# A change to a kernel

A Trainium2 kernel in raw Bass. Each change is traced through the code before it is run; then its result is given, and at the end why.

## The kernel

This version passes the check below. Parts that the changes do not touch are left out, as marked.

~~~python
from contextlib import ExitStack
import numpy as np
import concourse.bass as bass
from concourse import mybir
F32 = mybir.dt.float32
BF16 = mybir.dt.bfloat16
U8 = mybir.dt.uint8
U32 = mybir.dt.uint32
I32 = mybir.dt.int32
ALU = mybir.AluOpType
ACT = mybir.ActivationFunctionType
AX = mybir.AxisListType
P = 128
B, S, D = 16, 256, 128
T = B * S // P
QT = S // P
NK, C = 1601, 96
KT = -(-NK // P)
TAIL = NK - (KT - 1) * P
H0, DH0, TOPK = 4, 32, 32
NST, L = 64, S
H1, DH1 = 16, 8
E = 8
CAP = B * S // E
HID = 4 * D
SLOTS = T + E - 1
ROW = 2 * D + 4
EPS = 1e-5
BIG = 1e30
GONE = -3e38
GT = 4
NG = T // GT
PICK = 51
PIECES = [(c, min(PICK, NK - c)) for c in range(0, NK, PICK)]
# ... lines 35 to 41 left out
class Steps:
    def __init__(self, eng, sem):
        self.eng, self.sem, self.n = eng, sem, 0
    def add(self, ins):
        ins.then_inc(self.sem, 1)
        self.n += 1
        return ins
# ... lines 49 to 51 left out
    def link(self, ins):
        self.add(ins)
        self.after()
        return ins
    def restart(self):
        self.after()
        self.eng.sem_clear(self.sem)
        self.n = 0
def setup_phase(nc, a, k):
    with ExitStack() as ctx:
        def sb(name, shape, dt=F32):
            return ctx.enter_context(nc.sbuf_tensor(name, shape, dt))
        sems = []
        def sem(name):
            sems.append(ctx.enter_context(nc.semaphore(name)))
            return sems[-1]
# ... lines 68 to 96 left out
        modg = sb("modg", [P, 1])
# ... lines 98 to 104 stand in the diff
        dt_done, args_done, sins_done, mags_done = sem("dt_done"), sem("args_done"), sem("sins_done"), sem("mags_done")
# ... lines 106 to 113 left out
        def _(sp):
            for dst, src in ((wq[:, :], a["L0_xattn_Wq"]), (wk[:, :], a["L0_xattn_Wk"]), (wv[:, :], a["L0_xattn_Wv"]),
# ... lines 116 to 118 left out
                sp.dma_start(dst, src).then_inc(in_w, 16)
            for n, name in enumerate(("A_re", "A_im", "C_re", "C_im")):
                for c in range(2):
                    sp.dma_start(par_d[:, n, c, :], a["L0_xattn_" + name]).then_inc(in_par, 16)
            sp.dma_start(X[:, :, :], a["x"].rearrange("b (h p) d -> p (b h) d", p=P)).then_inc(in_x, 16)
# ... lines 124 to 140 left out
        def _(pool):
            g = nc.gpsimd
            st = Steps(pool, pool_step)
            for dst, name in ((gin, "L0_xattn_g_norm_in"), (bin_, "L0_xattn_b_norm_in"), (dt_b, "L0_xattn_log_dt")):
                pool.dma_start(dst[:, :], a[name].partition_broadcast(P)).then_inc(in_row, 16)
            pool.dma_start(modg[:, :], a["L0_xattn_mod_gate"].partition_broadcast(P)).then_inc(in_row, 16)
            for i, name in enumerate(("g_xattn", "g_ffn")):
                pool.dma_start(gates[:, 2 * i:2 * i + 2], a[name].partition_broadcast(P)).then_inc(in_row, 16)
            pool.dma_start(dskip[:, :], a["L0_xattn_D_skip"].unsqueeze(1)).then_inc(in_row, 16)
            for i, name in enumerate(("in", "out")):
                pool.dma_start(k.WVF[C:C + 1, 2 * D * i:2 * D * i + 2 * D],
                               a["L0_xattn_b_film_" + name].unsqueeze(0)).then_inc(in_row, 16)
# ... lines 153 to 345 left out
        with nc.Block() as clearing:
            @clearing.gpsimd
            def _(pool):
                for used in sems:
                    pool.sem_clear(used)
def attention0_phase(nc, a, k):
    NS = QT * H0
    with ExitStack() as ctx:
        def sb(name, shape, dt=F32):
            return ctx.enter_context(nc.sbuf_tensor(name, shape, dt))
        def sem(name):
            return ctx.enter_context(nc.semaphore(name))
        ctxn = [sb(f"ctxn{i}", [P, KT, C]) for i in range(2)]
        ctxT = [sb(f"ctxT{i}", [C + 2, NK]) for i in range(2)]
        xn = [sb(f"xn{i}", [P, QT, D]) for i in range(2)]
        xT = sb("xT", [P, S])
        qT = [sb(f"qT{i}", [C + 1, H0, S]) for i in range(2)]
        sc = [sb(f"sc{i}", [P, NK]) for i in range(4)]
        pr = [sb(f"pr{i}", [P, NK]) for i in range(NS)]
        prT = sb("prT", [P, KT, P])
        diag = [sb(f"diag{i}", [P, P]) for i in range(NS)]
        top = sb("top", [P, 4, TOPK])
# ... lines 368 to 376 stand in the diff
        uT = sb("uT", [C + 1, P])
        fs = sb("fs", [P, 4 * D])
        kf = sb("kf", [P, NK])
        kpart = sb("kpart", [P, NK], BF16)
# ... lines 381 to 385 left out
        dps = ctx.enter_context(nc.psum_tensor("dps", [P, 512], F32))
        X0, XF, ident = k.X0, k.XF, k.ident
        ctx_in = [sem(f"ctx_in{i}") for i in range(2)]
# ... lines 389 to 401 stand in the diff
        PER = 17
        def prep_jobs(b, what):
            n = {"ctx": 4, "x": 1, "q": 2, "k": 4, "v": 4}[what]
            if first_batch(b):
                lo = {"ctx": 0, "x": 4, "q": 5, "k": 10, "v": 18}[what]
                return lo, lo + n
            lo = {"ctx": -3, "x": -11, "q": -10, "k": 9, "v": 18}[what]
            if isinstance(b, int) and b == 1 and what in ("x", "q"):
                lo += 1
            if isinstance(b, int) and b == B - 1:
                lo -= {"k": 3, "v": 7}.get(what, 0)
            return PER * b + lo, PER * b + lo + n
        def film_job(tile, b, last=False):
            return PER * b + ((10 if last else 13) if tile else 5)
# ... lines 416 to 422 stand in the diff
            step(0, 0, 1, True, False)
# ... lines 424 to 428 left out
        def _(sp):
            def load(b, par):
# ... lines 431 to 439 left out
                sp.dma_start(ctxT[par][C:C + 1, :], k.maskrow[bass.ds(b, 1), :]).then_inc(ctx_in[par], 16)
            def step(b, par, visit, first, last):
                if not last:
                    load(b + 1, 1 - par)
                for n in range(3):
                    sp.wait_ge(kparts_ready, 3 * b + n + 1)
                    sp.dma_start(k.keys[bass.ds(b, 1), n, :, :].rearrange("o p c -> (o p) c"),
                                 kpart[:, :]).then_inc(kparts_saved, 16)
                sp.wait_ge(misc_out, prep_jobs(b, "v")[1])
                sp.dma_start(k.values[bass.ds(b, 1), :, :].rearrange("o p c -> (o p) c"),
                             vs[:, :, :].rearrange("p n d -> p (n d)")).then_inc(vs_saved, 16)
# ... lines 451 to 453 left out
            sp.wait_ge(kparts_saved, 16 * 3 * B)
            sp.wait_ge(vs_saved, 16 * B)
        @block.gpsimd
        def _(pool):
# ... lines 458 to 467 left out
            def copy_x(b, par):
                st.link(g.tensor_copy(xn[par][:, :, :], X0[:, bass.ds(b * QT, QT), :]))
                pool.sem_inc(xn_ready, 1)
            def make_diag(b, s, first):
                pool.wait_ge(rden_ready, NS * b + s + 1)
# ... lines 473 to 479 stand in the diff
                st.link(g.tensor_tensor(x, x, fs[:, 0:D], ALU.mult))
                st.link(g.tensor_tensor(x, x, fs[:, D:2 * D], ALU.add))
# ... lines 482 to 513 stand in the diff
                film(T - QT + n, LAST_FILMS + n)
            pool.wait_ge(film_saved, 16 * T)
        @block.tensor
        def _(pe):
            t = nc.tensor
            def misc_job(job):
                if not (isinstance(job, int) and job == 0):
                    pe.wait_ge(misc_out, job)
# ... lines 522 to 556 left out
            def scores_of(b, par, s, j):
                if s == 0:
                    pe.wait_ge(misc_out, prep_jobs(b, "q" if first_batch(b) else "ctx")[1])
                if not (isinstance(j, int) and j == 0):
                    pe.wait_ge(scores_out, j)
                q = qT[par][:, s % H0, (s // H0) * P:(s // H0) * P + P]
                for c, n in CHUNKS:
                    ins = t.matmul(scores[:, c:c + n], q, ctxT[par][0:C + 1, c:c + n], start=True, stop=True)
# ... lines 565 to 571 stand in the diff
                for g in groups:
                    if not (isinstance(tile, int) and tile == 0 and g < 2):
                        pe.wait_ge(tps_out, TPG * tile + g - 1)
                    for kt in range(4 * g, min(4 * g + 4, KT)):
                        for h in range(H0):
                            ins = t.matmul(tps[g % 2][0:kn(kt), (kt % 4) * P:(kt % 4) * P + P],
                                           pr[s0 + h][:, kt * P:kt * P + kn(kt)], diag[s0 + h][:, :],
                                           start=(h == 0), stop=(h == H0 - 1))
                    ins.then_inc(tps_ready, 1)
            def times_ctx(tile, par):
                pe.wait_ge(tps_out, TPG * tile + TPG)
# ... lines 583 to 588 left out
                misc_job(job)
                t.matmul(misc[:, :], uT[:, :], k.WVF[:, :], start=True, stop=True).then_inc(misc_ready, 1)
# ... lines 591 to 597 stand in the diff
            prep_queries(0, 0)
            scores_of(0, 0, 0, 0)
            scores_of(0, 0, 1, 1)
            def step(b, par, visit, first, last):
                for s in range(NS):
                    if not (first and s == 0):
                        count_doubts((s - 1) % NS, NS * b + s - 1)
                    if s < NS - 2:
                        scores_of(b, par, s + 2, NS * b + s + 2)
                    elif not last:
                        scores_of(b + 1, 1 - par, s + 2 - NS, NS * b + s + 2)
# ... lines 609 to 634 left out
        def _(act):
            s_ = nc.scalar
            def misc_job(job):
                act.wait_ge(misc_ready, job + 1)
            def prep_ctx(b, par, groups):
                for g in groups:
                    c, n = CHUNKS[g]
                    misc_job(prep_jobs(b, "ctx")[0] + g)
                    s_.copy(ctxT[par][0:C, c:c + n], misc[0:C, 0:n]).then_inc(misc_out, 1)
            def prep_queries(b, par):
                job = prep_jobs(b, "x")[0]
                misc_job(job)
                s_.copy(xT[:, :], misc[:, 0:S]).then_inc(misc_out, 1)
                for g in range(2):
                    misc_job(job + 1 + g)
                    s_.copy(qT[par][0:C, 2 * g:2 * g + 2, :].rearrange("p h q -> p (h q)"),
                            misc[0:C, :]).then_inc(misc_out, 1)
            def prep_keys(b, groups):
                if groups[0] == 0 and not first_batch(b):
                    act.wait_ge(kparts_ready, 3 * b)
                for g in groups:
                    c, n = CHUNKS[g]
                    misc_job(prep_jobs(b, "k")[0] + g)
                    s_.activation(kf[:, c:c + n], misc[:, 0:n], ACT.Identity, bias=k.bk1[:, 0:1]).then_inc(misc_out, 1)
            def prep_values(b, groups):
                if groups[0] == 0 and not first_batch(b):
                    act.wait_ge(vs_saved, 16 * b)
                for g in groups:
                    misc_job(prep_jobs(b, "v")[0] + g)
                    n = min(4, KT - 4 * g)
                    rows_ = P if g < 3 else TAIL
                    s_.copy(vs[0:rows_, 4 * g:4 * g + n, :].rearrange("p n d -> p (n d)"),
                            misc[0:rows_, 0:n * P]).then_inc(misc_out, 1)
# ... lines 668 to 682 stand in the diff
                if groups[0] == 0 and not (isinstance(tile, int) and tile == 0):
                    act.wait_ge(ups_ready, tile)
                for g in groups:
                    act.wait_ge(tps_ready, TPG * tile + g + 1)
                    n = min(4, KT - 4 * g)
                    rows_ = P if g < 3 else TAIL
                    s_.copy(prT[0:rows_, 4 * g:4 * g + n, :].rearrange("p n q -> p (n q)"),
                            tps[g % 2][0:rows_, 0:n * P]).then_inc(tps_out, 1)
            def context_out(tile):
                act.wait_ge(ups_ready, tile + 1)
                if not (isinstance(tile, int) and tile == 0):
                    act.wait_ge(film_used, tile)
                s_.copy(uT[0:C, :], ups[0:C, 0:P]).then_inc(ups_out, 1)
            def film(tile, job):
                misc_job(job)
                if not (isinstance(tile, int) and tile == 0):
                    act.wait_ge(film_saved, 16 * tile)
                s_.copy(fs[:, :], misc[:, :]).then_inc(misc_out, 1)
# ... lines 701 to 704 left out
            def step(b, par, visit, first, last):
                for s in range(NS):
# ... lines 707 to 713 stand in the diff
                        probs_out(QT * b - 1, GROUPS[s])
                    if s == 3 and not first:
                        context_out(QT * b - 1)
                    if s - H0 in GROUPS:
                        probs_out(QT * b, GROUPS[s - H0])
                    if s == 7:
                        context_out(QT * b)
                    if s in (0, 4) and not first:
                        film(QT * b - (QT if s == 0 else 1), film_job(s // H0, b, last))
# ... lines 723 to 727 left out
                        prep_values(b, HALVES[s - 6])
# ... lines 729 to 736 stand in the diff
                    context_out(T - 1)
                film(T - QT + n, LAST_FILMS + n)
        @block.vector
# ... lines 740 to 769 stand in the diff
                    yield
            def step(b, par, visit, first, last):
# ... lines 772 to 776 left out
                for s in range(NS):
                    j = NS * b + s
                    if last and s == NS - 1:
                        ahead = iter(())
                    else:
                        dve.wait_ge(scores_out, j + 2)
                        dve.sem_inc(slot_begun, 1)
                        ahead = pieces_of(s + 1)
                    def link(ins):
                        st.add(ins)
                        done = st.n
                        for _ in range(2):
                            next(ahead, None)
                        dve.wait_ge(dve_step, done)
                    tp = top[:, s % 4, :]
# ... lines 792 to 823 stand in the diff
        toep = [ctx.enter_context(nc.sbuf_tensor(f"toep{i}", [P, CH, L], F32)) for i in range(2)]
        xc = [ctx.enter_context(nc.sbuf_tensor(f"xc{i}", [P, QT, CH, B], F32)) for i in range(2)]
        cv = [ctx.enter_context(nc.psum_tensor(f"cv{i}", [P, QT * CH * B], F32)) for i in range(2)]
        toep_in = [ctx.enter_context(nc.semaphore(f"toep_in{i}")) for i in range(2)]
        xc_ready, conv_done, conv_out, film_in, pool_passed = (
            ctx.enter_context(nc.semaphore(n)) for n in ("xc_ready", "conv_done", "conv_out", "film_in", "xc_passed"))
        XF, Y = k.XF, k.Y
        taps = bass.AP(k.kernpad.tensor, 1, [[1, P], [3 * P, D], [1, L]])
        flip = ctx.enter_context(nc.sbuf_tensor("flip", [P, P], F32))
        flip_ready, flipped, flip_out, flip_step = (ctx.enter_context(nc.semaphore(n)) for n in
# ... lines 834 to 844 left out
        def _(sp):
            def step(c, par, i, first):
                if not first:
                    sp.wait_ge(conv_done, c - 1)
                sp.dma_start(toep[par][:, :, :], taps[:, bass.ds(c * CH, CH), :]).then_inc(toep_in[par], 16)
# ... lines 850 to 853 left out
        def _(pool):
# ... lines 855 to 860 left out
            def step(c, par, i, first):
                if not first:
                    pool.wait_ge(conv_done, c - 1)
                pool.sem_inc(pool_passed, 1)
                nc.gpsimd.tensor_copy(xc[par][:, :, :, :], by_channel(XF, c)).then_inc(xc_ready, 1)
            walk(pool, step)
        @block.tensor
        def _(pe):
            pe.wait_ge(flip_ready, 1)
            for g in range(NG):
# ... lines 871 to 888 left out
        def _(act):
            for g in range(NG):
                act.wait_ge(flipped, g + 1)
                nc.scalar.copy(group(XF, g).rearrange("p j d -> p (j d)"), cv[g % 2][:, :]).then_inc(flip_out, 1)
# ... lines 893 to 897 left out
class GroupNorm:
    def __init__(self, nc, ctx, name):
# ... lines 900 to 904 left out
        self.var_ready = ctx.enter_context(nc.semaphore(name + "_var_ready"))
        self.rstd_ready = ctx.enter_context(nc.semaphore(name + "_rstd_ready"))
# ... lines 907 to 933 left out
def ffn0_phase(nc, a, k):
    with ExitStack() as ctx:
        def sb(name, shape, dt=F32):
            return ctx.enter_context(nc.sbuf_tensor(name, shape, dt))
        def sem(name):
            return ctx.enter_context(nc.semaphore(name))
# ... lines 940 to 945 left out
        tp = ctx.enter_context(nc.psum_tensor("f_tp", [P, 512], F32))
        hp = [ctx.enter_context(nc.psum_tensor(f"f_hp{i}", [P, 512], F32)) for i in range(2)]
        op = [ctx.enter_context(nc.psum_tensor(f"f_op{i}", [P, GT, D], F32)) for i in range(2)]
        X, X0, Y, FO, ident = k.X, k.X0, k.Y, k.FO, k.ident
        n_in, n_out = GroupNorm(nc, ctx, "n_in"), GroupNorm(nc, ctx, "n_out")
        rows_in, hn_ready, tp_ready, hT_ready = sem("rows_in"), sem("hn_ready"), sem("tp_ready"), sem("hT_ready")
        hid_ready, gelu_done, out_ready, out_read, dve_step = (sem("hid_ready"), sem("gelu_done"), sem("out_ready"),
# ... lines 953 to 1033 left out
def mixture0_phase(nc, a, k):
    with ExitStack() as ctx:
        def sb(name, shape, dt=F32):
            return ctx.enter_context(nc.sbuf_tensor(name, shape, dt))
        def sem(name):
            return ctx.enter_context(nc.semaphore(name))
        def ps(name, shape):
            return ctx.enter_context(nc.psum_tensor(name, shape, F32))
# ... lines 1042 to 1049 left out
        prior = [sb(f"m_prior{i}", [P, GT + 1, E], BF16) for i in range(2)]
# ... lines 1051 to 1053 left out
        before, all1 = sb("m_before", [P, P], BF16), sb("m_all1", [P, P], BF16)
        tp, small = ps("m_tp", [P, 512]), ps("m_small", [P, 512])
        wp, bp = ps("m_wp", [P, 512]), ps("m_bp", [P, GT, D])
        ep = [ps(f"m_ep{i}", [P, 4, D]) for i in range(4)]
        X, ident = k.X, k.ident
# ... lines 1059 to 1061 left out
        centred, exp_done, oh_ready, loc_ready, wt_ready, wp_ready, wtT_ready, bias_ready = (
            sem("m_centred"), sem("m_exp_done"), sem("m_oh_ready"), sem("m_loc_ready"), sem("m_wt_ready"),
            sem("m_wp_ready"), sem("m_wtT_ready"), sem("m_bias_ready"))
        exp_ready, exp_read, group_done, dve_step = (sem("m_experts_ready"), sem("m_experts_read"), sem("m_group_done"),
# ... lines 1066 to 1142 left out
        def _(pe):
# ... lines 1144 to 1152 left out
            def bias(g, par, started):
# ... lines 1154 to 1186 left out
        def _(act):
            def bias(g):
# ... lines 1189 to 1201 left out
def queries_phase(nc, a, k):
    with ExitStack() as ctx:
        def sb(name, shape, dt=F32):
            return ctx.enter_context(nc.sbuf_tensor(name, shape, dt))
        def sem(name):
            return ctx.enter_context(nc.semaphore(name))
# ... lines 1208 to 1211 left out
        tp = [ctx.enter_context(nc.psum_tensor(f"q_tp{i}", [P, 512], F32)) for i in range(2)]
        qp = [ctx.enter_context(nc.psum_tensor(f"q_qp{i}", [P, 512], F32)) for i in range(2)]
        X, ident = k.X, k.ident
# ... lines 1215 to 1217 left out
        parts_ready, dve_step = sem("q_parts_ready"), sem("q_dve_step")
# ... lines 1219 to 1257 left out
        def _(act):
            def step(g, par, first):
# ... lines 1260 to 1262 left out
                nc.scalar.activation(qf[par][:, :], qp[par][:, :], ACT.Identity, bias=k.bq1[:, 0:1],
                                     scale=DH1 ** -0.5).then_inc(qf_ready, 1)
# ... lines 1265 to 1275 left out
def attention1_phase(nc, a, k):
# ... lines 1277 to 1279 left out
    HG = H1 // 4
# ... lines 1281 to 1286 left out
    with ExitStack() as ctx:
        def sb(name, shape, dt=F32):
            return ctx.enter_context(nc.sbuf_tensor(name, shape, dt))
        def sem(name):
            return ctx.enter_context(nc.semaphore(name))
# ... lines 1292 to 1308 left out
        X, ident = k.X, k.ident
# ... lines 1310 to 1315 left out
        pe_passed, pool_passed, ks_ready = sem("a_pe_passed"), sem("a_pool_passed"), sem("ks_ready")
        ao_ready, aoT_ready, dve_step, pool_step = sem("ao_ready"), sem("aoT_ready"), sem("a_dve_step"), sem("a_pool_step")
# ... lines 1318 to 1332 left out
        def walk(eng, do):
            count = [0]
# ... lines 1335 to 1340 left out
            def batch(b, par, visits, first, follow):
                count[0] = 0
                for g in range(HG):
                    mg = (g + 1) % HG
                    ahead = 1 if g < HG - 1 else 2
# ... lines 1346 to 1427 left out
        def _(sp):
            kall = k.keys.rearrange("b n (pr o d) c -> b o n d pr c", o=2, d=DH1)
            qall = k.queries.rearrange("n (pr o d) c -> o n d pr c", o=2, d=DH1)
            def load(b, par, g, started):
                if started:
                    sp.wait_ge(pv_done, KT * (HG * (b - 2) + g + 1))
                pr = slice(2 * g, 2 * g + 2)
# ... lines 1435 to 1565 left out
        def _(dve):
# ... lines 1567 to 1574 left out
            def maxima(b, par, visit, h, q, c, opens, job, buf):
                dve.wait_ge(work_ready, job + 1)
                both = buf[:, :].rearrange("p (i w) -> p i w", i=2)[:, :, 0:WIN]
                v.tensor_reduce(mx4[:, q, h:h + 2, c], both, AX.X, ALU.max).then_inc(work_read, 1)
                maxima.last = job
            def split_maxima(b):
                dve.wait_ge(work_read, maxima.last + 1)
                st.link(v.tensor_reduce(mneg[:, :, :], mx4[:, :, :, :], AX.X, ALU.max, negate=True))
                rest = mneg[:, :, :].rearrange("p q (h o) -> p q o h", o=2)
# ... lines 1584 to 1608 left out
            def output(b, job, buf):
                dve.wait_ge(work_ready, job + 1)
                x = X[:, bass.ds(QT * b, QT), :].rearrange("p q d -> p (q d)")
# ... lines 1612 to 1614 left out
            do.maxima, do.guard, do.split_maxima = maxima, guard, split_maxima
            do.result, do.turn, do.output = result, turn, output
# ... lines 1617 to 1623 stand in the diff
        def sem(name):
            return ctx.enter_context(nc.semaphore(name))
        def ps(name, shape=(P, 512)):
            return ctx.enter_context(nc.psum_tensor(name, list(shape), F32))
# ... lines 1628 to 1645 left out
        before, all1 = sb("e_before", [P, P], BF16), sb("e_all1", [P, P], BF16)
# ... lines 1647 to 1660 left out
        tp = [ps(f"e_tp{i}") for i in range(2)]
# ... lines 1662 to 1664 left out
        X, ident = k.X, k.ident
# ... lines 1666 to 1674 left out
        x_in = [sem(f"e_x_in{i}") for i in range(XB)]
        xt_ready, xT_ready, h_ready, hr_ready = sem("e_xt_ready"), sem("e_xT_ready"), sem("e_h_ready"), sem("e_hr_ready")
        ht_ready, hrT_ready, y_ready, o_ready = (sem("e_ht_ready"), sem("e_hrT_ready"), sem("e_y_ready"),
                                                 sem("e_o_ready"))
# ... lines 1679 to 1686 stand in the diff
                sp.dma_start(dst, src).then_inc(bias_in, 16)
# ... lines 1688 to 1698 left out
            sp.dma_start(b2p[:, :, :], k.b2p).then_inc(halves_in, 16)
# ... lines 1700 to 1706 stand in the diff
            g_ = nc.gpsimd
# ... lines 1708 to 1711 left out
            st.add(g_.iota(slots[:, :], [[1, SLOTS]], base=0, channel_multiplier=0, allow_small_or_imprecise_dtypes=True))
# ... lines 1713 to 1715 left out
            st.add(g_.affine_select(out=before[:, :], in_=all1[:, :], compare_op=ALU.is_gt, fill=0.0, base=0,
# ... lines 1717 to 1729 left out
            for whole, parts in ((b1, b1h), (b2, b2h)):
                for n in range(3):
                    st.link(g_.tensor_copy(parts[n][:, :], whole[:, :]))
                    if n < 2:
                        st.link(g_.tensor_tensor(whole[:, :], whole[:, :], parts[n][:, :], ALU.subtract))
# ... lines 1735 to 1737 left out
            for j in range(T):
                g_.indirect_dma_start(out=k.sorted[:, :], out_offset=bass.IndirectOffsetOnAxis(posi[:, j:j + 1], 0),
# ... lines 1740 to 1753 stand in the diff
            st = Steps(dve, dve_step)
            for j in range(T):
                st.add(v.bn_stats(stats[:, j, :], X[:, j, :]))
# ... lines 1757 to 1800 left out
            st.link(v.tensor_tensor(past[:, :, :], over(slots[:, :], E), rows(ends[:, :], SLOTS), ALU.is_ge))
            st.link(v.tensor_reduce(who[:, :], past[:, :, :], AX.X, ALU.add))
# ... lines 1803 to 1808 left out
                v.tensor_copy(hrT[s % 2][:, :, :], ht[s % 2][:, :, :]).then_inc(hrT_ready, 1)
# ... lines 1810 to 1820 stand in the diff
            finish(SLOTS - 1)
        @block.tensor
        def _(pe):
            t = nc.tensor
            pe.wait_ge(w_in, 16 * 4)
            def begin(g):
# ... lines 1827 to 1829 left out
                for j in range(GT):
                    ins = t.transpose(tp[g % 2][:, j * P:j * P + P], R[:, GT * g + j, 0:D], ident[:, :])
# ... lines 1832 to 1850 left out
                     ).then_inc(loc_ready, 1)
# ... lines 1852 to 1858 stand in the diff
            def first(s, e):
# ... lines 1860 to 1862 left out
                t.matmul(hp[s % 2][:, :], xT[s % 2][:, :], w1[:, bass.ds(e, 1), :].rearrange("p o h -> p (o h)"),
                         start=True, stop=False)
                t.matmul(hp[s % 2][:, :], one3[:, :], b1p[:, bass.ds(e, 1), :].rearrange("p o h -> p (o h)"),
# ... lines 1866 to 1898 left out
        def _(act):
            s_ = nc.scalar
            for g in range(NG):
# ... lines 1902 to 1904 left out
                s_.copy(hT[g % 2][:, :], tp[g % 2][:, :]).then_inc(hT_ready, 1)
            def turned(s):
# ... lines 1907 to 1909 left out
                s_.copy(xT[s % 2][:, :], tp[s % 2][:, 0:P]).then_inc(xT_ready, 1)
            turned(0)
            turned(1)
            for s in range(SLOTS):
# ... lines 1914 to 1916 left out
                s_.activation(hr[s % 2][:, :], hp[s % 2][:, :], ACT.Relu).then_inc(hr_ready, 1)
                if s + 2 < SLOTS:
# ... lines 1919 to 1921 left out
def flamingo_kernel(nc, a, out):
    with ExitStack() as ctx:
        k = Kept()
        ctx.enter_context(nc.allow_non_contiguous_dma(reason="hidden biases, a few KB, laid out by channel"))
        def sb(name, shape, dt=F32):
            return ctx.enter_context(nc.sbuf_tensor(name, shape, dt))
# ... lines 1928 to 1933 stand in the diff
        k.mhalf = sb("mhalf", [P, T])
# ... lines 1935 to 1946 left out
        with ExitStack() as layer0:
            def sb0(name, shape, dt=F32):
                return layer0.enter_context(nc.sbuf_tensor(name, shape, dt))
# ... lines 1950 to 1962 left out
            with ExitStack() as attn0:
                def sba(name, shape, dt=F32):
                    return attn0.enter_context(nc.sbuf_tensor(name, shape, dt))
                k.X0 = sba("X0", [P, T, D])
                k.XF = sba("XF", [P, T, D])
                with ExitStack() as folded:
                    def sbf(name, shape, dt=F32):
                        return folded.enter_context(nc.sbuf_tensor(name, shape, dt))
# ... lines 1971 to 2003 left out
~~~

## The check

Each version is built for the chip and then run in the instruction-level simulator with its race detector on. The run must end, and the outputs must be finite and agree with the reference within bounds. A version can fail by a data race, a semaphore race, a deadlock, NaN or inf, wrong values, a read of memory that it has not written, or a refusal by the build. The simulator fills memory that was never written with NaN and refuses most reads of bytes that still belong to an earlier tile.

## Change 1, to the kernel above

~~~diff
--- before.py
+++ after.py
@@ -98,7 +98,7 @@
         gin, bin_ = sb("gin", [P, D]), sb("bin", [P, D])
         ps = [ctx.enter_context(nc.psum_tensor(f"ps_s{i}", [P, 512], F32)) for i in range(8)]
         X, X0, XF, ident = k.X, k.X0, k.XF, k.ident
-        in_w, in_par, in_x, in_row = sem("in_w"), sem("in_par"), sem("in_x"), sem("in_row")
+        in_w, in_par, in_x, in_row = sem("in_w"), sem("in_par"), sem("in_x"), k.in_row
         in_mask, in_g = sem("in_mask"), sem("in_g")
         consts, pool_step, dve_step = sem("consts"), sem("pool_step"), sem("dve_step")
         tr_done, tr_out, wfold, table_k = sem("tr_done"), sem("tr_out"), sem("wfold"), sem("table_k")
@@ -368,9 +368,10 @@
         etop = sb("etop", [P, 2, TOPK])
         cand = [sb(f"cand{i}", [P, len(PIECES), 8]) for i in range(2)]
         cleft = sb("cleft", [P, len(PIECES), 8])
-        rest = sb("rest", [P, 2])
+        count = sb("count", [P, 2])
         doubt = sb("doubt", [P, 2])
-        doubts = sb("doubts", [1, 1], mybir.dt.int32)
+        doubts = sb("doubts", [1, 2], I32)
+        cut, cutoff = sb("cut", [P, NS]), sb("cutoff", [P, NS])
         onecol = sb("onecol", [P, 1])
         negm, den = sb("negm", [P, NS]), sb("den", [P, NS])
         rden = sb("rden", [P, NS])
@@ -389,13 +390,14 @@
         ready, xn_ready = sem("ready"), sem("xn_ready")
         scores_ready, scores_out = sem("scores_ready"), sem("scores_out")
         misc_ready, misc_out = sem("misc_ready"), sem("misc_out")
-        negm_ready, exp_done, top_ready, den_done, pr_ready = (sem("negm_ready"), sem("exp_done"), sem("top_ready"),
-                                                               sem("den_done"), sem("pr_ready"))
+        thr_ready, cut_ready, below_ready, kept_ready = sem("thr_ready"), sem("cut_ready"), sem("below_ready"), sem("kept_ready")
+        settled, exp_done, den_done = sem("settled"), sem("exp_done"), sem("den_done")
         rden_ready, diag_ready = sem("rden_ready"), sem("diag_ready")
         tps_ready, tps_out, ups_ready, ups_out = sem("tps_ready"), sem("tps_out"), sem("ups_ready"), sem("ups_out")
-        film_used, film_saved, kparts_ready, kparts_saved, vs_saved = (sem("film_used"), sem("film_saved"), sem("kparts_ready"),
+        film_used, film_saved, kparts_ready, kparts_saved, vs_saved = (sem("film_used"), k.film_saved, sem("kparts_ready"),
                                                            sem("kparts_saved"), sem("vs_saved"))
-        doubt_ready, doubts_ready, general_step = sem("doubt_ready"), sem("doubts_ready"), sem("general_step")
+        doubt_ready, doubts_ready, doubts_out, general_step = (sem("doubt_ready"), sem("doubts_ready"), sem("doubts_out"),
+                                                               sem("general_step"))
         slot_begun, pool_passed = sem("slot_begun"), sem("pool_passed")
         dve_step, pool_step = sem("dve_step"), sem("pool_step")
         block = ctx.enter_context(nc.Block())
@@ -416,7 +418,8 @@
         LAST_FILMS = PER * (B - 1) + 15
         TPG = 4
         HALVES = ((0, 1), (2, 3))
-        GROUPS = {1: (0,), 2: (1, 2), 3: (3,)}
+        GROUPS = {2: (0, 1), 3: (2, 3)}
+        STEEP, LIMIT = 2.0 ** 80, 2.0 ** 46
         def first_batch(b):
             return isinstance(b, int) and b == 0
         def walk(eng, step):
@@ -473,7 +476,18 @@
                 if not first and s < NS - 2:
                     pool.wait_ge(tps_ready, TPG * (QT * (b - 1) + s // H0 + 1))
                 pool.sem_inc(pool_passed, 1)
-                g.tensor_scalar(diag[s][:, :], ident[:, :], rden[:, s:s + 1], None, ALU.mult).then_inc(diag_ready, 1)
+                g.tensor_scalar(diag[s][:, :], ident[:, :], rden[:, s:s + 1], k.tmask[:, bass.ds(QT * b + s // H0, 1)],
+                                ALU.mult, ALU.mult).then_inc(diag_ready, 1)
+            def cut_of(s, j):
+                pool.wait_ge(thr_ready, j + 1)
+                c = cut[:, s:s + 1]
+                st.link(g.tensor_scalar(c, top[:, s % 4, TOPK - 1:TOPK], LIMIT, -LIMIT, ALU.min, ALU.max))
+                st.add(g.tensor_scalar(cutoff[:, s:s + 1], c, STEEP, 0.0, ALU.mult, ALU.add))
+                st.link(g.tensor_scalar(negm[:, s:s + 1], top[:, s % 4, 0:1], -1.0, 0.0, ALU.mult, ALU.add))
+                pool.sem_inc(cut_ready, 1)
+            def keep_of(s, j):
+                pool.wait_ge(below_ready, j + 1)
+                g.tensor_tensor(pr[s][:, :], sc[s % 4][:, :], pr[s][:, :], ALU.subtract).then_inc(kept_ready, 1)
             def film(t, job):
                 pool.wait_ge(misc_out, job + 1)
                 x = XF[:, bass.ds(t, 1), :].rearrange("p o d -> p (o d)")
@@ -482,32 +496,39 @@
                 pool.dma_start(k.film_out[bass.ds(t, 1), :, :].rearrange("o p d -> (o p) d"), fs[:, 2 * D:4 * D]
                                ).then_inc(film_saved, 16)
                 pool.sem_inc(film_used, 1)
-            def split_keys(b):
-                pool.wait_ge(misc_out, prep_jobs(b, "k")[1])
-                for n in range(3):
+            def split_keys(b, s):
+                if s == 3:
+                    pool.wait_ge(misc_out, prep_jobs(b, "k")[1])
+                n = (s - 3) // 2
+                if s % 2:
                     if n or not first_batch(b):
                         pool.wait_ge(kparts_saved, 48 * b + 16 * n)
                     pool.sem_inc(pool_passed, 1)
                     st.link(g.tensor_copy(kpart[:, :], kf[:, :]))
                     pool.sem_inc(kparts_ready, 1)
-                    if n < 2:
-                        st.link(g.tensor_tensor(kf[:, :], kf[:, :], kpart[:, :], ALU.subtract))
+                else:
+                    st.link(g.tensor_tensor(kf[:, :], kf[:, :], kpart[:, :], ALU.subtract))
             copy_x(0, 0)
             st.restart()
             def step(b, par, visit, first, last):
                 for s in range(NS):
                     if s == 0 and not last:
                         copy_x(b + 1, 1 - par)
+                    j = NS * b + s
+                    if not (first and s == 0):
+                        keep_of((s - 1) % NS, j - 1)
+                    cut_of(s, j)
                     if not (first and s < 2):
                         make_diag(b if s >= 2 else b - 1, (s - 2) % NS, first)
                     if s == 0 and not first:
                         film(QT * (b - 1), film_job(0, b))
-                    if s == 3:
-                        split_keys(b)
+                    if s >= 3:
+                        split_keys(b, s)
                     if s == 4 and not first:
                         film(QT * b - 1, film_job(1, b, last))
                 st.restart()
             walk(pool, step)
+            keep_of(NS - 1, NS * B - 1)
             for s in (NS - 2, NS - 1):
                 make_diag(B - 1, s, False)
             for n in range(QT):
@@ -565,7 +586,7 @@
                 ins.then_inc(scores_ready, 1)
             def transpose_probs(tile, s0, jobs, groups):
                 if groups[0] == 0:
-                    pe.wait_ge(pr_ready, jobs)
+                    pe.wait_ge(exp_done, jobs)
                     pe.wait_ge(diag_ready, jobs)
                     if not (isinstance(tile, int) and tile == 0):
                         pe.wait_ge(ups_out, tile)
@@ -591,7 +612,7 @@
             def count_doubts(s, j):
                 pe.wait_ge(doubt_ready, j + 1)
                 if not isinstance(j, int) or j > 0:
-                    pe.wait_ge(pr_ready, j)
+                    pe.wait_ge(doubts_out, j)
                 t.matmul(dps[0:1, 0:1], doubt[:, s % 2:s % 2 + 1], onecol[:, :], start=True, stop=True).then_inc(doubts_ready, 1)
             pe.wait_ge(ready, 1)
             prep_ctx(0, 0, 1, range(4))
@@ -668,15 +689,22 @@
             def scores_out_of(s, j):
                 act.wait_ge(scores_ready, j + 1)
                 if not isinstance(j, int) or j >= 4:
-                    act.wait_ge(pr_ready, j - 3)
+                    act.wait_ge(settled, j - 3)
+                    act.wait_ge(kept_ready, j - 3)
                 s_.copy(sc[s % 4][:, :], scores[:, 0:NK]).then_inc(scores_out, 1)
-            def exp_of(b, s, j, first):
-                act.wait_ge(negm_ready, j + 1)
-                if not first:
-                    act.wait_ge(tps_ready, TPG * (QT * (b - 1) + s // H0 + 1))
-                s_.activation(pr[s][:, :], sc[s % 4][:, :], ACT.Exp, bias=negm[:, s:s + 1]).then_inc(exp_done, 1)
+            def below_of(s, j):
+                act.wait_ge(cut_ready, j + 1)
+                s_.activation(pr[s][:, :], sc[s % 4][:, :], ACT.Relu, bias=cutoff[:, s:s + 1], scale=-STEEP
+                              ).then_inc(below_ready, 1)
+            def exp_of(s, j):
+                act.wait_ge(kept_ready, j + 1)
+                act.wait_ge(settled, j + 1)
+                s_.activation(pr[s][:, :], pr[s][:, :], ACT.Exp, bias=negm[:, s:s + 1]).then_inc(exp_done, 1)
+            def doubts_of(s, j):
+                act.wait_ge(doubts_ready, j + 1)
+                s_.copy(doubts[0:1, s % 2:s % 2 + 1], dps[0:1, 0:1]).then_inc(doubts_out, 1)
             def denominator(s, j):
-                act.wait_ge(top_ready, j + 1)
+                act.wait_ge(settled, j + 1)
                 s_.activation(etop[:, s % 2, :], top[:, s % 4, :], ACT.Exp, bias=negm[:, s:s + 1],
                               accum_out=den[:, s:s + 1]).then_inc(den_done, 1)
             def probs_out(tile, groups):
@@ -707,7 +735,11 @@
                     j = NS * b + s
                     if not (first and s < 2):
                         denominator((s - 2) % NS, j - 2)
-                    exp_of(b, s, j, first)
+                    if not (first and s == 0):
+                        doubts_of((s - 1) % NS, j - 1)
+                        below_of((s - 1) % NS, j - 1)
+                    if not (first and s < 2):
+                        exp_of((s - 2) % NS, j - 2)
                     if not (last and s >= NS - 2):
                         scores_out_of(s + 2, j + 2)
                     if s in GROUPS and not first:
@@ -729,8 +761,11 @@
                     if s in (4, 5) and not last:
                         prep_ctx(b + 1, 1 - par, HALVES[s - 4])
             walk(act, step)
+            doubts_of(NS - 1, NS * B - 1)
+            below_of(NS - 1, NS * B - 1)
             for s in (NS - 2, NS - 1):
                 denominator(s, NS * (B - 1) + s)
+                exp_of(s, NS * (B - 1) + s)
             for n in range(QT):
                 if n:
                     probs_out(T - 1, range(TPG))
@@ -740,30 +775,27 @@
         def _(dve):
             v = nc.vector
             st = Steps(dve, dve_step)
-            def weight(b, s, j):
+            def weight(s, j):
                 dve.wait_ge(den_done, j + 1)
-                st.link(v.reciprocal(rden[:, s:s + 1], den[:, s:s + 1]))
-                st.link(v.tensor_tensor(rden[:, s:s + 1], rden[:, s:s + 1],
-                                        k.tmask[:, bass.ds(QT * b + s // H0, 1)], ALU.mult))
-                dve.sem_inc(rden_ready, 1)
-            def select_all(s):
+                v.reciprocal(rden[:, s:s + 1], den[:, s:s + 1]).then_inc(rden_ready, 1)
+            def select_all(s, j):
                 every = Steps(dve, general_step)
-                x, tp = sc[s % 4][:, :], top[:, s % 4, :]
+                x, tp, kept = sc[s % 4][:, :], top[:, s % 4, :], pr[s][:, :]
+                dve.wait_ge(kept_ready, j + 1)
+                every.link(v.tensor_copy(kept, x))
                 for r in range(TOPK // 8):
                     every.link(v.max(tp[:, 8 * r:8 * r + 8], x))
                     every.link(v.match_replace(x, tp[:, 8 * r:8 * r + 8], x, GONE))
-                every.link(v.scalar_tensor_tensor(out=pr[s][:, :], in0=x, scalar=-2e38, in1=pr[s][:, :],
-                                                  op0=ALU.is_le, op1=ALU.mult))
+                every.link(v.tensor_scalar(x, x, -2e38, -BIG, ALU.is_gt, ALU.mult))
+                every.link(v.tensor_tensor(kept, kept, x, ALU.add))
                 every.restart()
             def settle(s, j):
-                dve.wait_ge(doubts_ready, j + 1)
+                dve.wait_ge(doubts_out, j + 1)
                 dve.sem_inc(slot_begun, 1)
-                st.link(v.tensor_copy(doubts[:, :], dps[0:1, 0:1]))
-                n = dve.value_load(doubts[0:1, 0:1], min_val=0, max_val=P)
-                with dve.If(n > 0):
-                    select_all(s)
-                dve.sem_inc(top_ready, 1)
-                dve.sem_inc(pr_ready, 1)
+                n = dve.value_load(doubts[0:1, s % 2:s % 2 + 1], min_val=0, max_val=P * len(PIECES) * 9)
+                with dve.If(n > P * TOPK):
+                    select_all(s, j)
+                dve.sem_inc(settled, 1)
             def pieces_of(s):
                 for n, (c, w) in enumerate(PIECES):
                     st.add(v.max(cand[s % 2][:, n, :], sc[s % 4][:, c:c + w]))
@@ -792,32 +824,25 @@
                     x, y = (t[:, :, :].rearrange("p n e -> p (n e)") for t in (cand[s % 2], cleft))
                     for r in range(TOPK // 8):
                         link(v.max(tp[:, 8 * r:8 * r + 8], x))
-                        if r == 0:
-                            link(v.tensor_scalar(negm[:, s:s + 1], tp[:, 0:1], -1.0, None, ALU.mult))
-                            dve.sem_inc(negm_ready, 1)
-                            if not (first and s < 2):
-                                weight(b if s >= 2 else b - 1, (s - 2) % NS, j - 2)
-                        link(v.match_replace(y, tp[:, 8 * r:8 * r + 8], x, GONE))
-                        x = y
-                    st.add(v.tensor_reduce(rest[:, 0:1], cand[s % 2][:, :, 7], AX.X, ALU.max))
-                    link(v.tensor_reduce(rest[:, 1:2], y, AX.X, ALU.max))
-                    d = doubt[:, s % 2:s % 2 + 1]
-                    link(v.tensor_reduce(d, rest[:, :], AX.X, ALU.max))
-                    link(v.tensor_scalar(d, d, tp[:, TOPK - 1:TOPK], None, ALU.is_ge))
-                    dve.sem_inc(doubt_ready, 1)
+                        if r < TOPK // 8 - 1:
+                            link(v.match_replace(y, tp[:, 8 * r:8 * r + 8], x, GONE))
+                            x = y
+                    dve.sem_inc(thr_ready, 1)
+                    c, x = count[:, s % 2:s % 2 + 1], cand[s % 2][:, :, :].rearrange("p n e -> p (n e)")
+                    link(v.tensor_scalar(y, x, tp[:, TOPK - 1:TOPK], 0.0, ALU.is_ge, ALU.add, accum_out=c))
+                    v.tensor_scalar(y[:, 0:len(PIECES)], cand[s % 2][:, :, 7], tp[:, TOPK - 1:TOPK], c, ALU.is_ge, ALU.add,
+                                    accum_out=doubt[:, s % 2:s % 2 + 1]).then_inc(doubt_ready, 1)
                     for _ in ahead:
                         pass
+                    if not (first and s < 2):
+                        weight((s - 2) % NS, j - 2)
                     if not (first and s == 0):
                         settle((s - 1) % NS, j - 1)
-                    dve.wait_ge(exp_done, j + 1)
-                    dve.sem_inc(slot_begun, 1)
-                    st.link(v.scalar_tensor_tensor(out=pr[s][:, :], in0=sc[s % 4][:, :], scalar=tp[:, TOPK - 1:TOPK],
-                                                   in1=pr[s][:, :], op0=ALU.is_ge, op1=ALU.mult))
                 st.restart()
             walk(dve, step)
             settle(NS - 1, NS * B - 1)
             for s in (NS - 2, NS - 1):
-                weight(B - 1, s, NS * (B - 1) + s)
+                weight(s, NS * (B - 1) + s)
 def conv_phase(nc, a, k):
     CH = 16
     with ExitStack() as ctx:
@@ -1617,7 +1642,7 @@
             do.batch_end = st.restart
             walk(dve, do)
 def mixture1_phase(nc, a, k):
-    XB, OB = 4, 4
+    XB, OB = 8, 4
     with ExitStack() as ctx:
         def sb(name, shape, dt=F32):
             return ctx.enter_context(nc.sbuf_tensor(name, shape, dt))
@@ -1679,8 +1704,8 @@
         stored = [sem(f"e_stored{i}") for i in range(OB)]
         dve_step, pool_step = sem("e_dve_step"), sem("e_pool_step")
         block = ctx.enter_context(nc.Block())
-        def loads(s):
-            return 16 * (s // XB + 1)
+        def nth(s, n):
+            return 16 * (s // n + 1)
         @block.sync
         def _(sp):
             for dst, src in ((b1[:, :], a["L1_ffn_b1"]), (b2[:, :], a["L1_ffn_b2"])):
@@ -1700,7 +1725,7 @@
             sp.wait_ge(sorted_in, 16 * T)
             for s in range(SLOTS):
                 if s >= XB:
-                    sp.wait_ge(stored[s % OB], loads(s - XB))
+                    sp.wait_ge(stored[s % OB], nth(s - XB, OB))
                 sp.dma_start(xs[s % XB][:, :], k.sorted[s * P:s * P + P, :]).then_inc(x_in[s % XB], 16)
         @block.gpsimd
         def _(pool):
@@ -1740,14 +1765,14 @@
                                       in_=R[:, j, :], in_offset=None).then_inc(sorted_in, 16)
             out = k.out.rearrange("b s d -> (b s) d")
             for s in range(SLOTS):
-                pool.wait_ge(x_in[s % XB], loads(s))
+                pool.wait_ge(x_in[s % XB], nth(s, XB))
                 pool.wait_ge(o_ready, s + 1)
                 g_.indirect_dma_start(out=out, out_offset=bass.IndirectOffsetOnAxis(
                                           xs[s % XB][:, 2 * D:2 * D + 1].bitcast(U32), 0),
                                       in_=ob[s % OB][:, :], in_offset=None, bounds_check=B * S - 1, oob_is_err=False
                                       ).then_inc(stored[s % OB], 16)
             for i in range(OB):
-                pool.wait_ge(stored[i], loads(SLOTS - OB + (i - SLOTS) % OB))
+                pool.wait_ge(stored[i], nth(SLOTS - OB + (i - SLOTS) % OB, OB))
         @block.vector
         def _(dve):
             v = nc.vector
@@ -1810,11 +1835,11 @@
             def finish(s):
                 dve.wait_ge(y_ready, s + 1)
                 if s >= OB:
-                    dve.wait_ge(stored[s % OB], loads(s - OB))
+                    dve.wait_ge(stored[s % OB], nth(s - OB, OB))
                 v.scalar_tensor_tensor(out=ob[s % OB][:, :], in0=yp[s % 2][:, 0:D], scalar=k.TG[:, 3:4],
                                        in1=xs[s % XB][:, D:2 * D], op0=ALU.mult, op1=ALU.add).then_inc(o_ready, 1)
             for s in range(SLOTS):
-                dve.wait_ge(x_in[s % XB], loads(s))
+                dve.wait_ge(x_in[s % XB], nth(s, XB))
                 turned(s)
                 if s:
                     finish(s - 1)
@@ -1852,7 +1877,7 @@
             pe.wait_ge(halves_in, 32)
             pe.wait_ge(who_ready, 1)
             def turn_in(s):
-                pe.wait_ge(x_in[s % XB], loads(s))
+                pe.wait_ge(x_in[s % XB], nth(s, XB))
                 if s >= 2:
                     pe.wait_ge(xT_ready, s - 1)
                 t.transpose(tp[s % 2][:, 0:P], xs[s % XB][:, 0:D], ident[:, :]).then_inc(xt_ready, 1)
@@ -1928,6 +1953,7 @@
         def dram(name, shape, dt=F32):
             return nc.dram_tensor(name, shape, dt, kind="Internal").ap()
         k.out = out
+        k.in_row, k.film_saved = ctx.enter_context(nc.semaphore("in_row")), ctx.enter_context(nc.semaphore("film_saved"))
         k.X = sb("X", [P, T, D])
         k.ident = sb("ident", [P, P])
         k.ones = sb("ones", [1, P])
~~~

### Trace

1. The hunks, in order:
   - Setup: `in_row` becomes `k.in_row`, outside `sems`.
   - Attention0 buffers: `rest` becomes `count [P,2]`, `doubts` becomes `[1,2]`, `cut`/`cutoff [P,8]` are new.
   - Semaphores: `thr_ready, cut_ready, below_ready, kept_ready, settled, doubts_out` are new. `negm_ready, top_ready, pr_ready` go. `film_saved` moves to `k`.
   - `GROUPS` becomes {2:(0,1), 3:(2,3)}; `STEEP`, `LIMIT` are added.
   - Pool: `diag` takes `tmask`; `cut_of` and `keep_of` are added; `split_keys` is spread over s=3..7.
   - PE: waits move to `exp_done` and `doubts_out`.
   - ACT: `below_of`, `exp_of` two slots late, `doubts_of`.
   - DVE: `weight`, `select_all`, `settle`, the candidate count, and the closing `exp_done` wait with its `st.link` removed.
   - Mixture1: `XB` becomes 8, `loads(s)` becomes `nth(s, n)`.
   - Top level: two persistent semaphores.

2. Persistent semaphores. `in_row` leaves the clearing list, but its name stays allocated for the whole kernel, so no later phase inherits a nonzero count. The same holds for `film_saved`, which starts at zero for attention0. Closed.

3. Can the new ring deadlock? Take j=10.
   - ACT: `denominator(8)` needs `settled>=9`, from DVE step 9. `doubts_of(9)` needs PE `count_doubts(9)`, which needs `doubt_ready>=10`, from DVE step 9. `below_of(9)` needs `cut_ready>=10`, from Pool step 9. `exp_of(8)` needs `kept_ready>=9`, also Pool step 9.
   - DVE step 10: `scores_out>=12` comes from ACT step 9. `weight(8)` needs ACT's `denominator(8)`. `settle(9)` needs `doubts_out>=10`, from ACT step 10. A taken branch needs `kept_ready>=10`, from Pool step 10 after ACT's `below_of(9)`.
   - Ends: ACT drains with `doubts_of(7...)`, `below_of`, then `denominator`/`exp_of`, and Pool has `keep_of(NS - 1, NS * B - 1)`. No cycle among the printed lines. The PE body in lines 609 to 634 is left out.

4. Transposes. Tile 0 of a batch is taken at s=6: slots 0..3 have `exp_of(3)` and `make_diag(3)` at s=5. Tile 1 is taken at s=2 of the next batch, after both at s=1. The `pr[s]` write lost its `tps_ready` wait: is the old read finished? For slots 0..3 ACT passed `tps_ready` in `probs_out` at s=6,7 of the previous batch. For 4..7 it did so at s=2,3, before `below_of(4)` at s=5. The Trainium skill's TensorE page has matmuls completing in program order, so the last one's increment covers the group. Closed.

5. `sc[s%4]`. `scores_out_of(j+2)` waits `settled>=j-1` and `kept_ready>=j-1`, covering slot j-2, the previous owner. ACT's own `below_of(j-2)` is covered through `kept_ready`. `top[:, s%4]`: before slot j, DVE passed `den_done` for j-4, and ACT reached that only after `cut_ready` for j-4. `doubt[s%2]`: `settle(j-2)` passed `doubts_out>=j-1`. `dps`: PE waits `doubts_out>=j` before slot j's matmul. `doubts[s%2]`: ACT at step j+1 passed `settled>=j`, which follows the `value_load` of j-2. All close.

6. Arithmetic. Below is Relu(2^80(thr-x)), exactly 0 at x=thr with a single-rounding FMA. `cutoff` is at most 2^126. A masked score near -1e30 could make an inf. The maskrow values are left out, so this stays open but unproved. Count: 32 pieces, so c ≤ 256 and full pieces ≤ 32, matching `len(PIECES) * 9`; n > 4096 means some row exceeds 32. That requires scalar 2 to seed the accumulator, on which the Trainium skill does not say.

7. DVE neighbours, because a block with waits was removed. `pieces_of(s+1)` issues 32 maxima as `st.add(v.max(cand[s % 2]...))`, without waits. Each `link` advances two, and waits only for `done`, recorded before those two. The new step has 4 max, 3 match_replace and 1 tensor_scalar links: 8 links, 16 pieces. The final 16 are issued by `for _ in ahead`.
   What waits for them? The old step ended in `st.link(v.scalar_tensor_tensor(...))`, whose wait on `dve_step` covered every earlier add. That line is gone. `weight` is now a bare reciprocal with `.then_inc(rden_ready, 1)`, and `settle` no longer has `st.link(v.tensor_copy(doubts...))`.

8. Following step j=2 into j=3, same batch. After the pieces of slot 3 are written to `cand[1]`: `den_done>=1`, reciprocal, `doubts_out>=2`, `value_load`, `settled`. Then `scores_out>=5`, `slot_begun`, and at once `v.max(tp[:, 0:8], x)` with x = `cand[1]`. No wait on `dve_step` stands between.
   Could another wait imply it? `doubts_out>=2` stems from `doubt_ready` 2, in step 1. `scores_out>=5` stems from ACT step 2, needing `settled>=1`. `den_done>=1` stems from slot 0. None follows slot 3's pieces. `dve.sem_inc` comes after them, but DVE waits on nothing derived from it, and it is a sequencer operation.
   `st.restart()` repairs only batch boundaries. Lines 772 to 776 sit before the slot loop, so they cannot supply a per-slot wait; the loop body from `for s in range(NS)` to the first max is fully printed.

9. Is program order enough? The Trainium skill's VectorE page says the per-op DRAIN does not make a same-engine read after write safe, and that a semaphore or one intervening DVE op removed staleness in measurements. A reciprocal does stand between from j=2 on. In the first two slots `weight` is skipped: at s=0 nothing but sequencer work separates the last piece of slot 1 from slot 1's first `v.max`. That is a bare read after write on `cand[1]`, present on every schedule.

10. Related place: the doubt `tensor_scalar` reads `cand[s%2][:, :, 7]` and signals only `doubt_ready`. In the next step, pieces of s+2 overwrite that buffer right after the first max is issued, also without a wait on that read. The old reductions were all linked. This is write after read on one engine.

11. Pool. `cut` is linked before `cutoff`; `cutoff` is an add but the following `negm` link waits the total. `keep_of` waits `below_ready`. `split_keys`: s=3,5,7 copy (n=0,1,2), s=4,6 subtract (n=0,1), each linked. Closed.

12. Mixture1. s=8 waits `stored[0]>=nth(0,4)=16`; s=12 waits `nth(4,4)=32`. Slots s and s-8 share `stored[s%4]` since 8 is a multiple of 4, and `finish(s)` waits for s-4 before the next store, so one store per semaphore is in flight. Growth is 4*1040=4160 bytes; the total cannot be formed.

13. Weighing: the ring and the mixture change hold. The lost `dve_step` wait leaves slot 1's first `v.max` reading candidates that unwaited maxima on the same engine wrote, met in batch 0 between s=0 and s=1. The forecast is a data race on `cand`. The chief doubt is whether the detector counts a same-engine pair; the possible inf in step 6 ranks behind.

Verdict before the run: it fails with a data race (chance of passing: 35 in 100).

### Result

The version failed with a data race.

~~~text
RaceCondition: Single-core race (core 0)
READ(cand1) without proper synchronization with prior op WRITE(cand1) which is DVE instruction #133, but this READ is only synchronized with DVE instructions through #132.
Prior Instruction I-3554 : DVE Max out=[dt.float32@cand1_set+112:[[256, 128], [1, 8]]] in=[dt.float32@sc1_set+714:[[1601, 128], [1, 51]]]  update:S[dve_step]++1
Current Instruction I-3576 : DVE Max out=[dt.float32@top_set+32:[[128, 128], [1, 8]]] in=[dt.float32@cand1_set:[[256, 128], [1, 256]]]  update:S[dve_step]++1
~~~

## Trying a fix

Steps 7 to 9 found this fault. I-3554, DVE #133, is piece 14 of slot 1, issued after the eighth link's operation, #132. That link waits only through #132 before I-3576 reads `cand1`. One `st.after()` behind the drained pieces also orders step 10's earlier doubt read.

~~~diff
--- before.py
+++ after.py
@@ -835,4 +835,5 @@
                     for _ in ahead:
                         pass
+                    st.after()
                     if not (first and s < 2):
                         weight((s - 2) % NS, j - 2)
~~~

The wait covers all 16 trailing pieces before the next slot reads them. Those pieces follow the doubt instruction, so their completion also orders its access to `cand` and `cleft`. The wait depends only on DVE work already issued, so it adds no cross-engine cycle and no space. A hidden numerical error or another race from the large rewrite remains possible, but the printed handshakes otherwise close; passing is likely. Chance of passing: 84 in 100.

The patched version stopped with an error in the simulator.

~~~text
RuntimeError: Attempt to update semaphore #160 e_pool_step but uncleared and last updated by slot_begun
~~~

### A second try, on top of the first

The first try removed the race on `cand1`; another fault now shows. `e_pool_step` in `mixture1_phase` receives semaphore #160 while it still carries increments from attention0's `slot_begun`. The change adds six names and removes three in attention0, keeps `in_row` and `film_saved` allocated, and adds four `x_in` semaphores through `XB = 8`. Likely, allocation now goes past the numbers that `setup_phase` cleared and reaches attention0's. `attention0_phase` has no closing clear, and only its step counters restart. A repair can clear every semaphore that this phase releases, since the others may be reused too. It can do so after the main block ends and before release. A callback registered before the block does this and keeps the deeper ring.

~~~diff
--- before.py
+++ after.py
@@ -354,6 +354,8 @@
         def sb(name, shape, dt=F32):
             return ctx.enter_context(nc.sbuf_tensor(name, shape, dt))
+        sems = []
         def sem(name):
-            return ctx.enter_context(nc.semaphore(name))
+            sems.append(ctx.enter_context(nc.semaphore(name)))
+            return sems[-1]
         ctxn = [sb(f"ctxn{i}", [P, KT, C]) for i in range(2)]
         ctxT = [sb(f"ctxT{i}", [C + 2, NK]) for i in range(2)]
@@ -401,4 +403,11 @@
         slot_begun, pool_passed = sem("slot_begun"), sem("pool_passed")
         dve_step, pool_step = sem("dve_step"), sem("pool_step")
+        def clear_used():
+            with nc.Block() as clearing:
+                @clearing.gpsimd
+                def _(pool):
+                    for used in sems:
+                        pool.sem_clear(used)
+        ctx.callback(clear_used)
         block = ctx.enter_context(nc.Block())
         PER = 17
~~~

The exit stack closes the main block first, then runs the clearing block, then releases the semaphores. All the numbers from attention0 thus reach later phases at zero, in whatever order they are reused. `film_saved` stays allocated and is left out. The risks are an increment still unordered with its clear, a block opened during exit being refused, and a later numerical fault. The same form of clear in `setup_phase` makes passing likely. Chance of passing: 77 in 100.

The patched version passed the check.

The run confirms that both faults are gone in the simulator; the patched version was not run on a chip. The patch cures them. `st.after()` makes DVE finish the slot's last pieces before the reciprocal and `settle`, so that overlap is given up; the ring and `XB = 8` stay. The run does not prove that every semaphore in the list needed its clear. Which released numbers are handed out again, and in what order, is inferred from the one message; the allocator and many of the phases' semaphore lines are not printed. Phases after attention0 would need the same clear if their numbers were reused.

## Why change 1 failed

A read needs a wait that covers the write, or an explicit drain of the engine between them, even when both are on one engine: this is the rule that the message applies. Before the change, the slot's closing `st.link(v.scalar_tensor_tensor(...))` waited for every earlier add on `dve_step`. The VectorE page also calls such a read unsafe, but reports that one intervening DVE op removed the staleness. Many follow piece 14, and piece 31's bytes are read last, so harm on a chip is unclear.

The second fault has its own rule, from the simulator's message: a semaphore number that passes to a new name while it still carries increments must be cleared before the new name updates it. `setup_phase` does so with its `clearing` block. Before the change no such reuse was reported, so attention0's counts could be left standing.

The trace in hindsight. The forecast was right about the first fault. Steps 7 to 9 decided it. They stress the last piece; the message names piece 14, the first of 18 unwaited pieces. Step 10 is false in "The old reductions were all linked": of the three, the one into `rest[:, 0:1]` was `st.add`, covered by the next link's wait. The overwrite that step 10 found is ordered in the patched version, because the trailing pieces of the slot follow the doubt read.

The trace missed the second fault. Step 2 is right about the two persistent semaphores but did not ask which numbers the larger count hands on, and step 13's "the ring and the mixture change hold" is false for the mixture, whose `e_pool_step` inherited a count.

The first result settles step 13's doubt whether a same-engine pair counts. The pass shows that step 6's possible inf spoiled no output on these inputs; it does not settle the accumulator seed, since no run shows which way `dve.If` went. Steps 3 and 4 rest partly on left-out PE lines, and step 12's 1040 bytes on an unprinted dtype.

To carry over. When a change removes the last linked instruction of a loop body, list every earlier add on that engine whose only wait was that link, and check each later reader of what those adds wrote, the next iteration's first one included. When a change adds semaphores, check also that every number it may cause to be reused was cleared.
